# A change to a kernel

A Trainium2 kernel in raw Bass. Each change is traced through the code before it is run; then its result is given, and at the end why.

## The inputs

From the reference program:

~~~python
kernel_name = 'mk_seq_preln_d2_jaxref_r8_7bec94'
~~~

The reference program's inputs, by name, type and shape:

~~~text
L0_attn_hidden_states: float32 [2, 512, 256]
L0_attn_k_cache: float32 [2, 512, 16, 16]
L0_attn_v_cache: float32 [2, 512, 16, 16]
L0_attn_cos: float32 [2, 512, 16]
L0_attn_sin: float32 [2, 512, 16]
L0_attn_Wq: float32 [256, 256]
L0_attn_Wk: float32 [256, 256]
L0_attn_Wv: float32 [256, 256]
L0_attn_Wo: float32 [256, 256]
L0_attn_Wg: float32 [256, 256]
L0_attn_Wb: float32 [256, 16]
L0_attn_conv_wq: float32 [256, 4]
L0_attn_conv_wk: float32 [256, 4]
L0_attn_conv_wv: float32 [256, 4]
L0_attn_norm_w: float32 [16]
L0_ffn_gate_w: float32 [8, 256]
L0_ffn_expert_fc1: float32 [8, 176, 256]
L0_ffn_expert_fc2: float32 [8, 176, 256]
L0_ffn_expert_proj: float32 [8, 256, 176]
L0_ffn_shared_fc1: float32 [704, 256]
L0_ffn_shared_fc2: float32 [704, 256]
L0_ffn_shared_proj: float32 [256, 704]
L0_ffn_shared_gate_w: float32 [1, 256]
L1_attn_Wqkv: float32 [256, 2560]
L1_attn_Wo: float32 [2048, 256]
L1_ffn_gate_w: float32 [16, 256]
L1_ffn_w_gate: float32 [16, 176, 256]
L1_ffn_w_up: float32 [16, 176, 256]
L1_ffn_w_down: float32 [16, 256, 176]
~~~

## The kernel

This version passes the check below. Parts that the changes do not touch are left out, as marked.

~~~python
from contextlib import ExitStack
import numpy as np
import concourse.bass as bass
from concourse import mybir
P = 128
BATCH, SEQ, DIM = 2, 512, 256
TOK = BATCH * SEQ
NT = TOK // P
KD = DIM // P
HALF = TOK // 2
EPS = 1e-5
H0, D0, CONV = 16, 16, 4
CH = 16
NCH = SEQ // CH
HH = P // D0
# ... lines 16 to 41 left out
    def by(self, instruction, k=1):
        self.n += k
        return instruction.then_inc(self.sem, k)
def build(nc, io):
    ctx = ExitStack()
    with ctx:
# ... lines 48 to 51 left out
        bank = [ctx.enter_context(nc.psum_tensor(f"bank{i}", [P, 512], F32)) for i in range(8)]
# ... lines 53 to 55 left out
        ident = sb("ident", [P, P])
# ... lines 57 to 84 left out
        class Norm:
# ... lines 86 to 103 left out
            def act(self, act):
                for half in range(2):
                    tiles = slice(half * 4, half * 4 + 4)
                    act.wait_ge(ln_mv.sem, 4 * half + 4)
                    nc.scalar.activation(std[:, tiles], mv[:, tiles, 1], ACT.Sqrt, bias=eps_ln[:]).then_inc(ln_std, 1)
                for q in range(2 * KD):
                    half, k = q // KD, q % KD
                    act.wait_ge(ln_tp, q + 1)
                    nc.scalar.copy(xnT[:, k, half * HALF:(half + 1) * HALF], bank[q][:]).then_inc(ln_xT, 1)
            def pe(self, pe):
                for q in range(2 * KD):
                    half, k = q // KD, q % KD
                    pe.wait_ge(ln_xn, 4 * (half + 1))
                    for j in range(4):
                        mm = nc.tensor.transpose(bank[q][:, j * P:(j + 1) * P],
                                                 xn[:, half * 4 + j, k * P:(k + 1) * P], ident[:])
                    mm.then_inc(ln_tp, 1)
        norm = Norm()
        rest = make_rest(nc, io, sem, sb, arena, bank, dict(
            x_sb=x_sb, xn=xn, xnT=xnT, ident=ident, causal_t=causal_t, stats=stats, mv=mv, std=std, rstd=rstd,
            eps_ln=eps_ln, warm=warm, rw=rw, tri=tri, w0=w0, s_xres=s_xres, s_const=s_const, n_const=n_const,
            ln_st=ln_st, ln_mv=ln_mv, ln_rs=ln_rs, ln_std=ln_std, ln_xn=ln_xn, ln_tp=ln_tp, ln_xT=ln_xT))
        attn0 = make_attn0(nc, io, sem, sb, arena, bank, rest, dict(
            warm=warm, xnT=xnT, xn=xn, ident=ident, headmask=headmask, w0=w0, wo0=wo0, conv_w=conv_w, norm_w=norm_w,
# ... lines 128 to 131 left out
        def _(sp):
            for j in range(2):
                sp.dma_start(x_sb[:, 2 * j:2 * j + 2, :], io["x"][:, 2 * j:2 * j + 2, :]).then_inc(s_x[j].sem, 16)
            sp.dma_start(ident[:], io["ident"]).then_inc(s_id.sem, 16)
# ... lines 136 to 153 left out
        def _(act):
            act.wait_ge(s_eps, 2)
            nc.scalar.activation(warm[:, 1:2], warm[:, 0:1], ACT.Sqrt)
# ... lines 157 to 170 left out
def make_rest(nc, io, sem, sb, arena, bank, g):
    warm, spare = g["warm"], iter(range(2, 10))
    x_sb, xn, xnT, ident, causal_t, stats, mv, std, rstd, eps_ln, rw, tri, w0 = (
        g[n] for n in ("x_sb", "xn", "xnT", "ident", "causal_t", "stats", "mv", "std", "rstd", "eps_ln", "rw", "tri", "w0"))
# ... lines 175 to 189 left out
    qr, rt, ru, on, oT = (at(16912 + SEQ * i, SEQ) for i in range(5))
# ... lines 191 to 319 left out
    class Rest:
# ... lines 321 to 328 left out
        def ln_std(self, act, e):
            sl = 2 * (e % 4)
            act.wait_ge(ln_mv.sem, NT + 2 * e + 2)
            nc.scalar.activation(std[:, sl:sl + 2], mv[:, sl:sl + 2, 1], ACT.Sqrt, bias=eps_ln[:]).then_inc(ln_std, 1)
# ... lines 333 to 342 left out
        def ln_turn(self, pe, e):
            pe.wait_ge(ln_xn, NT + 2 * e + 2)
            for k in range(KD):
                for i, n in enumerate(LN[e]):
                    mm = nc.tensor.transpose(LN_BANK[e][:, (2 * k + i) * P:(2 * k + i + 1) * P],
                                             xn[:, n, k * P:(k + 1) * P], ident[:])
            mm.then_inc(ln_tp, 1)
        def ln_evac(self, act, e):
# ... lines 351 to 358 left out
            nc.scalar.copy(dst, src).then_inc(ln_xT, 1)
# ... lines 360 to 372 left out
        def route_a(self, dve, r):
# ... lines 374 to 378 left out
            nc.vector.tensor_tensor(c.lg[:], ps, c.sm[:, 0, :].unsqueeze(2).to_broadcast([P, 4, E]),
# ... lines 380 to 388 left out
        def route_b1(self, dve, r):
# ... lines 390 to 394 left out
            step(dve, nc.vector.tensor_tensor(c.ex[:], c.ex[:], c.sm[:, 1, :].unsqueeze(2).to_broadcast([P, 4, E]), ALU.mult))
            p_i = c.ex.unsqueeze(3).to_broadcast([P, 4, E, E])
            p_j = c.ex.unsqueeze(2).to_broadcast([P, 4, E, E])
            step(dve, nc.vector.tensor_tensor(c.gt[:], p_j, p_i, ALU.is_gt))
            step(dve, nc.vector.tensor_tensor(c.eq[:], p_j, p_i, ALU.is_equal))
        def route_b2(self, dve, r):
# ... lines 401 to 403 left out
            step(dve, nc.vector.tensor_tensor(eqf, eqf, tri[s][:].unsqueeze(1).to_broadcast([P, 4, E * E]), ALU.mult))
# ... lines 405 to 420 left out
        def cw_turn(self, pe, r):
            s, _, bk = RT[r]
            pe.wait_ge(s_cw, r - 1)
            for l in range(4):
                mm = nc.tensor.transpose(bk[0:MOE_GATES[s], l * P:(l + 1) * P], scr[r].cw[:, l, :], ident[:])
            mm.then_inc(s_ct, 1)
        def cw_evac(self, act, r):
            s, _, bk = RT[r]
            act.wait_ge(s_ct, r - 1)
            nc.scalar.copy(cwT[0:MOE_GATES[s], r % 2, :], bk[0:MOE_GATES[s], :]).then_inc(s_cwT, 1)
        def places(self, pe, r):
# ... lines 432 to 440 left out
            for l in range(3):
                mm = nc.tensor.matmul(bk[:, o + E * (l + 1):o + 32].rearrange("p (t e) -> p t e", e=E), ones[:],
                                      dp.mk[:, r, l:l + 1, :].to_broadcast([P, 3 - l, E]),
                                      start=False, stop=(r == 0 and l == 2), skip_group_check=True)
            if r == 1:
                mm = nc.tensor.matmul(bk[:, o:o + 32].rearrange("p (t e) -> p t e", e=E), ones[:],
                                      dp.mks[:, 0:1, :].to_broadcast([P, 4, E]), start=False, stop=True, skip_group_check=True)
# ... lines 448 to 451 left out
        def place_read(self, dve, r):
            dve.wait_ge(s_pf, r + 1)
            ps = bank[7][:, 32 * r:32 * r + 32].rearrange("p (t e) -> p t e", e=8)
            nc.vector.tensor_tensor(dp.pos[:, r, :, :], ps, c_base[:].unsqueeze(1).to_broadcast([P, 4, 8]),
# ... lines 456 to 472 left out
        def block_table(self, dve):
            E, step = MOE[0][0], self.step
            bc = lambda a: a.unsqueeze(1).to_broadcast([P, E, E])
            step(dve, nc.vector.tensor_tensor(dp.over, bank[7][:, 64:64 + E].unsqueeze(2).to_broadcast([P, E, E]), bc(c_edge[:]),
# ... lines 477 to 481 left out
            row = c_row[:].unsqueeze(2).to_broadcast([P, NB, E])
            step(dve, nc.vector.tensor_tensor(dp.ge, row, dp.ce.unsqueeze(1).to_broadcast([P, NB, E]), ALU.is_ge))
            step(dve, nc.vector.tensor_reduce(dp.ej, dp.ge, AX.X, ALU.add))
            step(dve, nc.vector.tensor_tensor(dp.ge, dp.ge, dp.nb.unsqueeze(1).to_broadcast([P, NB, E]), ALU.mult))
# ... lines 486 to 491 left out
        def place_back(self, dve):
# ... lines 493 to 496 left out
            step(dve, nc.vector.tensor_tensor(v(dp.gp), v(dp.pos), dp.dl.unsqueeze(1).to_broadcast([P, 8, E]), ALU.add))
# ... lines 498 to 505 left out
        def block_turn(self, pe, j):
# ... lines 507 to 511 left out
            for k in range(KD):
                mm = nc.tensor.transpose(b_x[:, k * P:(k + 1) * P], xg[:, j % 3, k * P:(k + 1) * P], ident[:])
# ... lines 514 to 528 left out
        def block_hidden(self, pe, j):
# ... lines 530 to 534 left out
            for q in range(2):
                mm = nc.tensor.transpose(b_h[0:HB, q * P:(q + 1) * P], bh[:, j % 2, q * HB:(q + 1) * HB], ident[:])
# ... lines 537 to 547 left out
        def block_x(self, act, j):
# ... lines 549 to 551 left out
            nc.scalar.copy(xgT[:, j % 2, :, :], b_x[:, 0:DIM].rearrange("p (k n) -> p k n", k=KD)).then_inc(s_bxe, 1)
# ... lines 553 to 557 left out
        def block_y(self, act, j):
# ... lines 559 to 561 left out
            nc.scalar.copy(yo[:, j % 3, :], b_yb[:, 0:DIM]).then_inc(s_bye, 1)
# ... lines 563 to 609 left out
        def load_cb(self, sp, M):
# ... lines 611 to 614 left out
            for a, b, e in pieces[M]:
                src = cw_dram[2 * s + half, e:e + 1, c0:c0 + n].to_broadcast([b - a, n])
# ... lines 617 to 621 left out
        def sp(self, sp, attn0):
            sp.wait_ge(attn0.s_ft, 8)
# ... lines 624 to 627 left out
            zeros = attn0.zeros.unsqueeze(1).to_broadcast([P, 13, DIM])
# ... lines 629 to 690 left out
        def pool(self, pool):
# ... lines 692 to 717 left out
            for n in range(NH):
                pool.wait_ge(s_ex, n + 1)
                for o, gap in ((0, 512), (P_OFF[3], P)):
                    blocks = pr[:, o:o + 2 * gap].rearrange("p (a n) -> p a n", a=2)[:, :, 0:P]
                    nc.gpsimd.tensor_tensor(blocks, blocks, causal_t[:].unsqueeze(1).to_broadcast([P, 2, P]),
# ... lines 723 to 827 left out
        def turn(self, pe, n):
            for pair in range(2):
                pe.wait_ge(s_on, n * 2 + 1 + pair)
                for t in range(2):
                    o = (pair * 2 + t) * P
                    mm = nc.tensor.transpose(b_o[pair][:, t * P:(t + 1) * P], on[:, o:o + P], ident[:])
# ... lines 834 to 985 left out
        def v_evac(self, act, grp, src):
            act.wait_ge(s_v, grp + 1)
            nc.scalar.copy(v[:, grp, :, 0:DH], src[:].rearrange("p (k d) -> p k d", k=KT)).then_inc(s_ve, 1)
        def act(self, act, attn0):
            attn0.act_std(act, 3)
            self.ln_std(act, 2)
            for M in range(F0B):
                self.silu(act, M)
                if M == 1:
                    attn0.act_turn(act, 3)
                    self.ready(ACT.Sqrt)
# ... lines 997 to 1018 left out
            for M in range(F0B + 1, F0END):
                self.silu(act, M)
                if M == F0END - 4:
                    self.ready(ACT.Sqrt)
                    self.ln_std(act, 4)
                if M == F0END - 3:
                    self.ready(ACT.Sqrt)
# ... lines 1026 to 1091 left out
        def rotate(self, dve, name, src, dst):
# ... lines 1093 to 1095 left out
            nc.vector.tensor_tensor(rt[0:hd, :], src[hd:P, :], sinT[hd:P, :], ALU.mult).then_inc(s_rot, 1)
            nc.vector.tensor_tensor(rt[hd:P, :], src[0:hd, :], sinT[0:hd, :], ALU.mult).then_inc(s_rot, 1)
            nc.vector.tensor_tensor(ru, src[:], cosT, ALU.mult).then_inc(s_rot, 1)
            dve.wait_ge(s_rot, 3 * r + 3)
            nc.vector.tensor_tensor(dst, rt, ru, ALU.add).then_inc(s_qr, 1)
# ... lines 1101 to 1106 left out
        def dve(self, dve, attn0):
# ... lines 1108 to 1168 left out
            for n in range(NH):
# ... lines 1170 to 1186 left out
                for pair in range(2):
# ... lines 1188 to 1191 left out
                    nc.vector.tensor_tensor(on[:, pair * 2 * P:(pair + 1) * 2 * P].rearrange("p (t d) -> p t d", t=2),
                                            o[:, :, 0:DH],
                                            rc[:, 2 * pair:2 * pair + 2].unsqueeze(2).to_broadcast([P, 2, DH]),
# ... lines 1195 to 1248 left out
def make_attn0(nc, io, sem, sb, arena, bank, rest, g):
    xnT, xn, ident, headmask, w0, wo0, conv_w, norm_w = (
        g[n] for n in ("xnT", "xn", "ident", "headmask", "w0", "wo0", "conv_w", "norm_w"))
# ... lines 1252 to 1256 left out
    rt = at(0, 4096).rearrange("p (n h x) -> p n h x", n=NT, h=H0)
# ... lines 1258 to 1261 left out
    XO = 10240 + 2 * XYW
    comp = at(XO, 4096).rearrange("p (y j u) -> p y j u", y=2, j=CH)
    kc = at(XO + 4096, 2048).rearrange("p (a t) -> p a t", a=KD)
    vc = at(XO + 6144, 2048).rearrange("p (a t) -> p a t", a=KD)
    ftc = at(XO + 4096, 4096).rearrange("p (u y r) -> p u y r", u=P, y=2)
# ... lines 1267 to 1272 left out
    aul = at(XO + 14372, 2048).rearrange("p (j c i) -> p j c i", j=CH, c=8)
    pul = at(XO + 8192, 2048).rearrange("p (j c i) -> p j c i", j=CH, c=8)
    ful = [at(XO + 14372 + 2048 * (1 + y), 2048).rearrange("p (r c j) -> p r c j", r=CH, c=8) for y in range(2)]
# ... lines 1276 to 1283 left out
    hdiag = sb("hdiag", [P, 4, D0])
# ... lines 1285 to 1288 left out
    beta = sb("beta", [P, P])
    kn = sb("kn", [P, P])
    rkn = w0f[:, 1280:1408]
    warm = g["warm"]
    wn = sb("wn", [P, P])
    wz = sb("wz", [P, P])
# ... lines 1295 to 1302 left out
    hmc = lambda h: headmask[:, h * D0:h * D0 + 1]
    hm8 = headmask[:].rearrange("p (h x) -> p h x", x=D0)[:, :, 0]
# ... lines 1305 to 1311 left out
    s_siv = sem("a0_siv")
# ... lines 1313 to 1318 left out
    s_w = sem("a0_w")
    s_wt = sem("a0_wt")
    s_wul = sem("a0_wul")
    s_srk = sem("a0_srk")
# ... lines 1323 to 1328 left out
    s_ua = sem("a0_ua")
    s_uz = sem("a0_uz")
    s_el = sem("a0_el")
    s_qz = sem("a0_qz")
    s_qx = sem("a0_qx")
    s_kt = sem("a0_kt")
    s_rk = sem("a0_rk")
    s_vt = sem("a0_vt")
    s_rv = sem("a0_rv")
    s_kqm = sem("a0_kqm")
    s_kqe = sem("a0_kqe")
    s_g = sem("a0_g")
    s_ge = sem("a0_ge")
    s_ft = sem("a0_ft")
    s_fta = sem("a0_fta")
    s_sda = sem("a0_sda")
    s_sdd = sem("a0_sdd")
    s_sdp = sem("a0_sdp")
    s_xy = sem("a0_xy")
    s_xya = sem("a0_xya")
    s_xyd = sem("a0_xyd")
    s_sz = sem("a0_sz")
    s_seed = sem("a0_seed")
    s_sh = [sem(f"a0_sh{h}") for h in range(2)]
    s_uo = [sem(f"a0_uo{h}") for h in range(2)]
    s_uba = [sem(f"a0_uba{h}") for h in range(2)]
    s_ubd = [sem(f"a0_ubd{h}") for h in range(2)]
    s_su = [sem(f"a0_su{h}") for h in range(2)]
    s_oe = [sem(f"a0_oe{h}") for h in range(2)]
    s_fsq = sem("a0_fsq")
    s_fss = sem("a0_fss")
    s_fsd = sem("a0_fsd")
    s_fri = sem("a0_fri")
    s_fy = sem("a0_fy")
    s_ftt = sem("a0_ftt")
    s_fte = sem("a0_fte")
    s_fo = sem("a0_fo")
    s_one = sem("a0_one")
# ... lines 1367 to 1373 stand in the diff
    b_ft = (bank[4], bank[5], bank[7])
    early = bank[0:4]
    def fi_of(i):
        t, b, hh = i // 4, i // 2 % 2, i % 2
        return t, b, hh
    def xy_bank(i):
        return b_xy if i >= 4 else early[i]
    def xy_at(c, q):
        u, v, e = c // 4 % 2, c // 2 % 2, c % 2
        o = c // 8 % 2 * XYW + v * 2112 + u * 1056 + e * 512 + q * P
        return xyf[:, o:o + P]
    def place_c(c):
        return c // 2 % 2 * 4 + c // 4 * 2 + c % 2
    def xy_to(i, y, v):
        t, b, hh = fi_of(i)
        o = t % 2 * XYW + v * 2112 + 2 * hh * P + b * 64 + 32 * (y ^ v)
        return bass.AP(xyf.tensor, xyf.offset + o, [list(xyf.ap[0]), [P, 2], [528, 4], [1, CH]])
    def xy_x(i):
        t, b, hh = fi_of(i)
        o = t % 2 * XYW + 2 * hh * P + b * 64
        return bass.AP(xyf.tensor, xyf.offset + o, [list(xyf.ap[0]), [P, 2], [2112 + 32, 2], [528, 4], [1, CH]])
    def xy_from(i, y):
        return xy_bank(i)[:].rearrange("p (q y v c i) -> p q y v c i", q=2, y=2, v=2, c=4)[:, :, y, :, :, :]
    el_t, el_z, el_n = {}, {}, 0
    for m in range(CH + 2):
        el_n += (m < CH - 1) + (1 <= m - 2)
        if m < CH - 1:
            el_n += 1
            el_t[m] = el_n
        if 1 <= m - 2:
            el_n += 1
            el_z[m - 2] = el_n
    class Attn0:
        def __init__(self):
            self.s_ft, self.s_xy, self.s_xyd, self.s_sh, self.s_oe = s_ft, s_xy, s_xyd, s_sh, s_oe
            self.s_sz, self.zeros = s_sz, place[:].rearrange("p h x -> p (h x)")
        def sp(self, sp):
            sp.wait_ge(s_qz, 1)
            sp.wait_ge(s_siq, KD)
            for q in range(4):
                for j in range(4):
                    o = q % 2 * 64 + j * D0
                    sp.dma_start(qx[32 * j:32 * j + D0, q, :], qc[o:o + D0, q // 2, :]).then_inc(s_qx, 16)
        def pe(self, pe):
# ... lines 1418 to 1434 left out
            def betas():
                for n in range(NT):
                    for k in range(KD):
                        mm = nc.tensor.matmul(bank[0][:, n * H0:(n + 1) * H0], xnT[:, k, n * P:(n + 1) * P],
                                              w0[:, B_, k, ::D0], start=(k == 0), stop=(k == KD - 1),
                                              skip_group_check=True)
                mm.then_inc(s_b, 1)
            def sums(src, ready, dst, done):
                for a in range(KD):
                    pe.wait_ge(ready, a + 1)
                    for n in range(NT):
                        mm = nc.tensor.matmul(dst[:, n * H0 + a * 8:n * H0 + a * 8 + 8], src[:, a, n * P:(n + 1) * P],
# ... lines 1447 to 1458 left out
                        pe.wait_ge(s_pe, 12)
                    for y, src in enumerate((kc, qc)):
                        for r in range(4):
                            o = b * SEQ + t * P + (r if y == 0 else r % 2 * 2 + r // 2) * 32
                            mm = nc.tensor.matmul(bank[4 + gi % 4][r * 32:(r + 1) * 32, y * 256:(y + 1) * 256],
                                                  src[:, a, o:o + 32],
                                                  kbd[e % 3][:, b, 2 * r:2 * r + 2, :, :].rearrange("p c h j -> p (c h j)"),
                                                  start=True, stop=True, skip_group_check=True)
                    mm.then_inc(s_gr, 1)
            def turn_k(i):
                for j in range(4):
                    m = 4 * i + j
                    n, a = m // 2, m % 2
                    mm = nc.tensor.transpose(bank[1 + i % 2][:, j * P:(j + 1) * P], kc[:, a, n * P:(n + 1) * P], ident[:])
                mm.then_inc(s_kt, 1)
            grams(0, 0)
            grams(0, 1)
            betas()
            sums(sq[0], s_sqk, bank[3], s_ssk)
            grams(0, 2)
            grams(0, 3)
            pe.wait_ge(s_bs, 1)
            for i in range(4):
                grams(1, i)
                if i >= 2:
                    pe.wait_ge(s_rk, i - 1)
                turn_k(i)
            pe.wait_ge(s_w, 5)
            nc.tensor.transpose(bank[3][:, 0:P], wn[:], ident[:]).then_inc(s_wt, 1)
            for i in range(8):
                y, j0 = i // 4, 4 * (i % 4)
                if i == 0:
                    pe.wait_ge(s_cmp, 16)
                if i == 4:
                    pe.wait_ge(s_ua, 1)
                if i > 4:
                    pe.wait_ge(s_ua, i - 3)
# ... lines 1496 to 1501 stand in the diff
                    pe.wait_ge(s_uz, 3)
                if u == 1:
                    pe.wait_ge(s_uz, 4)
                if u >= 2:
                    pe.wait_ge(s_kqe, u - 1)
                for a in range(KD):
                    for b in range(BATCH):
                        o = b * SEQ + u * 64
                        mm = nc.tensor.matmul(bank[6 + u % 2][b * 64:(b + 1) * 64, a * 256:(a + 1) * 256],
                                              kc[:, a, o:o + 64], place[:].rearrange("p h x -> p (h x)"),
                                              start=True, stop=True, skip_group_check=True)
# ... lines 1513 to 1527 stand in the diff
                for j in range(2):
                    n = 2 * i + j
                    for k in range(KD):
                        mm = nc.tensor.matmul(bank[4 + i % 2][:, j * DIM:(j + 1) * DIM], xnT[:, k, n * P:(n + 1) * P],
                                              w0[:, G_, k, :], start=(k == 0), stop=(k == KD - 1), skip_group_check=True)
                mm.then_inc(s_g, 1)
            for i in range(8):
                y, r0 = i % 2, i // 2 * 4
                if i == 0:
                    pe.wait_ge(s_ge, 4)
                pe.wait_ge(s_el, el_z[r0 + 3] if y else el_t[r0 + 2])
# ... lines 1539 to 1545 stand in the diff
                t, b, hh = fi_of(i)
                n = b * 4 + t
                if i == 0:
# ... lines 1549 to 1555 stand in the diff
                pe.wait_ge(s_sdd, i + 1)
                pe.wait_ge(s_sdp, i + 1)
                for hq in range(2):
                    for h in range(4):
                        mm = nc.tensor.matmul(xy_bank(i)[h * 32:(h + 1) * 32, hq * 256:(hq + 1) * 256],
                                              rt[:, n, hh * 8 + hq * 4 + h, :],
                                              ftbd[i % 3][:, hq * 4 + h, :, :, :].rearrange("p y c r -> p (y c r)"),
                                              start=True, stop=True, skip_group_check=True)
                mm.then_inc(s_xy, 1)
            for i in range(4):
                units(i)
            pe.wait_ge(s_seed, 1)
            for h in range(2):
                nc.tensor.matmul(sacc[h][:, 0:256], ident[:], seed, start=True, stop=False, skip_group_check=True)
            for c in range(NCH):
                t, c8, par, u, s = c // 8, c % 8, c % 2, c // 4, c // 2 % 2
                if c8 == 0:
                    pe.wait_ge(s_xya, 4 * t + 4)
                    pe.wait_ge(s_xyd, 4 * t + 4)
                for h in range(2):
                    pe.wait_ge(s_sh[h], c + 1)
                    if par == 0 and c >= 4:
                        pe.wait_ge(s_oe[h], c // 2 - 1)
                    for j in range(2):
                        hq = 2 * h + j
                        mm = nc.tensor.matmul(uo[h][s][:, j * P:(j + 1) * P],
                                              xy_at(c, hq), sh[:, hq, :],
                                              start=(par == 0 and j == 0), stop=(par == 1), skip_group_check=True)
                    mm.then_inc(s_uo[h], 1)
                if par == 0 and c < 24:
                    units(4 + c // 2)
                if t and c8 == 4:
                    self.fin_turn(pe, t - 1)
                if t and c8 == 5:
                    self.fin_out(pe, t - 1)
                if c in (18, 26):
                    pe.wait_ge(s_xres.sem, t - 1)
                    rest.ln_turn(pe, t - 2)
# ... lines 1594 to 1606 left out
        def fin_turn(self, pe, t):
# ... lines 1608 to 1611 left out
            for j in range(4):
                mm = nc.tensor.transpose(b_fin[:, j * P:(j + 1) * P], fsq[:, j * P:(j + 1) * P], ident[:])
# ... lines 1614 to 1622 left out
        def act(self, act):
            act.wait_ge(s_pz, 3)
            def pads(t):
                for b in range(BATCH):
                    for a in range(KD):
                        q = t * 4 + b * 2 + a
                        act.wait_ge(s_pp, q + 1)
                        nc.scalar.copy(pad[t][:, a, b, CONV - 1:PADW], bank[4 + q % 4][:]).then_inc(s_pe, 1)
# ... lines 1631 to 1640 left out
            def cme(gi):
# ... lines 1642 to 1644 left out
                act.wait_ge(s_w, 1)
# ... lines 1646 to 1655 left out
                        qc[:, a, :].rearrange("p (n v u x) -> p n v u x", n=NT, v=2, u=2)[:, :, :, u, :],
                        qpre[:, a, :].rearrange("p (n u v x) -> p n v u x", n=NT, v=2, u=2)[:, :, :, u, :],
                        ACT.Silu)
                ins.then_inc(s_siq, 1)
            def silu_v(a):
                act.wait_ge(s_cvv, 4 * (a + 1))
                nc.scalar.activation(vc[:, a, :], vc[:, a, :], ACT.Silu).then_inc(s_siv, 1)
            pads(0)
            nc.scalar.activation(warm[:, 1:2], warm[:, 0:1], ACT.Silu)
            pads(1)
            silu_k(0)
            silu_k(1)
            act.wait_ge(s_sik, 1)
            kb(0)
            silu_q(0)
            pads(2)
            kb(1)
            silu_q(1)
            act.wait_ge(s_sik, 2)
            for a in range(KD):
                nc.scalar.activation(sq[0][:, a, :], kc[:, a, :], ACT.Square).then_inc(s_sqk, 1)
            kb(2)
            for e in range(8):
                cme(2 * e)
                cme(2 * e + 1)
                if e + 3 < 8:
                    kb(e + 3)
                if e == 1:
                    act.wait_ge(s_siq, 2)
                    for a in range(KD):
                        for u in range(2):
                            ins = nc.scalar.activation(
                                sq[1][:, a, :].rearrange("p (n u v x) -> p n u v x", n=NT, v=2, u=2)[:, :, u, :, :],
                                qc[:, a, :].rearrange("p (n v u x) -> p n v u x", n=NT, v=2, u=2)[:, :, :, u, :],
                                ACT.Square)
                        ins.then_inc(s_sqq, 1)
                if e == 2:
                    act.wait_ge(s_b, 1)
# ... lines 1694 to 1699 stand in the diff
                    act.wait_ge(s_pz, 6)
                for jj in range(4):
                    j = 4 * i + jj
# ... lines 1703 to 1736 stand in the diff
            def xye(i):
                act.wait_ge(s_xy, i + 1)
                if i == 0:
                    act.wait_ge(s_sz, 1)
                if i >= 8:
                    act.wait_ge(s_uo[0], 8 * (i // 4 - 1))
                    act.wait_ge(s_uo[1], 8 * (i // 4 - 1))
                nc.scalar.copy(xy_x(i), xy_from(i, 0)).then_inc(s_xya, 1)
            for i in range(4):
                spread(i)
            for i in range(4):
                xye(i)
            spread(4)
            act.wait_ge(s_one, 1)
            for c in range(NCH):
                t, c8, par, u, s = c // 8, c % 8, c % 2, c // 4, c // 2 % 2
                if c < NCH - 1:
                    for h in range(2):
                        act.wait_ge(s_uo[h], c + 1)
                        if c == 0:
                            act.wait_ge(s_sz, 2)
                        if c >= 1:
                            act.wait_ge(s_su[h], c)
                        rows = slice(s * 32, s * 32 + 32)
                        src = uo[h][s][rows, 0:256].rearrange("p (j b n) -> p j b n", j=2, b=2)[:, :, 0, :]
                        dst = ub[s][rows, 2 * h:2 * h + 2, 0:64]
                        if par:
                            ins = nc.scalar.activation(dst, src, ACT.Copy, scale=evod[rows, 1:2])
                        else:
                            ins = nc.scalar.copy(dst, src)
                        ins.then_inc(s_uba[h], 1)
                if c == NCH - 1:
                    rest.exps(act, 0)
                if par:
                    for h in range(2):
                        act.wait_ge(s_uo[h], c + 1)
                        if c8 == 1 and t >= 2:
                            act.wait_ge(s_fy, 2 * (t - 2) + 1)
                        for b in range(BATCH):
                            o = b * 64 + (1 - s) * 32
                            pr = c8 // 2
                            ins = nc.scalar.copy(
# ... lines 1779 to 1795 left out
        def act_std(self, act, t):
            act.wait_ge(s_fss, 2 * t + 2)
            nc.scalar.activation(fst[1], fst[0], ACT.Sqrt).then_inc(s_fsd, 1)
        def act_turn(self, act, t):
            act.wait_ge(s_ftt, t + 1)
            nc.scalar.copy(fyt, b_fin[:]).then_inc(s_fte, 1)
        def pool(self, pool):
            for t in range(3):
                pool.memset(pad[t][:, :, :, 0:CONV - 1], 0.0).then_inc(s_pz, 1)
            pool.memset(xyf, 0.0).then_inc(s_sz, 1)
            pool.memset(place[:], 0.0).then_inc(s_pz, 1)
            pool.wait_ge(s_pz, 4)
            pool.wait_ge(s_cst.sem, g["n_cst"])
            pool.wait_ge(g["s_id"].sem, 16)
            nc.gpsimd.tensor_copy(place[:, :, 0:D0], ident[:].rearrange("p (h d) -> p h d", d=D0)).then_inc(s_one, 1)
            for e in range(8):
                a, t = e // 4, e % 4
                pool.wait_ge(s_sik, a + 1)
                if e >= 3:
                    pool.wait_ge(s_gr, 2 * (e - 3) + 2)
                for h in KBP:
                    ins = nc.gpsimd.tensor_scalar(
                        kbd[e % 3][:, :, :, h, :],
                        kc[:, a, :].rearrange("p (b t c j) -> p b t c j", b=BATCH, t=4, c=8)[:, :, t, :, :],
                        hmc(h), 1.0, ALU.mult, ALU.mult)
                ins.then_inc(s_kbp, 1)
            pool.wait_ge(s_gr, 16)
            pool.memset(ful[0], 0.0).then_inc(s_pz, 1)
            pool.memset(ful[1], 0.0).then_inc(s_pz, 1)
            pool.wait_ge(s_pz, 6)
            for r in range(CH):
                ins = pool.memset(ful[0][:, r, :, r:r + 1], 1.0)
            ins.then_inc(s_pz, 1)
            pool.wait_ge(s_const.sem, n_const)
            for k in range(KD):
                nc.gpsimd.tensor_scalar(wo0[:, k, :], wo0[:, k, :], norm_w[:, 0:1], 1.0, ALU.mult, ALU.mult).then_inc(s_one, 1)
            pool.wait_ge(s_ut, 8)
            pool.memset(at(XO, 4096), 0.0).then_inc(s_qz, 1)
            nc.gpsimd.memset(hdiag[:], 0.0).then_inc(s_pz, 1)
            nc.gpsimd.memset(seed, 0.0).then_inc(s_pz, 1)
            pool.wait_ge(s_pz, 9)
            for h in range(4):
                rows = slice(32 * h, 32 * h + 32)
                nc.gpsimd.memset(hdiag[rows, h, :], 1.0)
                for x in range(4):
                    ins = nc.gpsimd.tensor_copy(seed[rows, x * 64 + h * D0:x * 64 + (h + 1) * D0],
# ... lines 1842 to 1847 stand in the diff
            pool.memset(place[:], 0.0).then_inc(s_sz, 1)
            def spread(i):
                t, b, hh = fi_of(i)
# ... lines 1851 to 1862 stand in the diff
            def finish_sq(t):
                o = fin[t % 2]
                pool.wait_ge(s_oe[0], 4 * t + 4)
                pool.wait_ge(s_oe[1], 4 * t + 4)
                if t:
                    pool.wait_ge(s_ftt, t)
                nc.gpsimd.tensor_tensor(fsq, o, o, ALU.mult).then_inc(s_fsq, 1)
            def finish_y(t):
                o = fin[t % 2]
                pool.wait_ge(s_fri, t + 1)
                ov = o.rearrange("p (n d) -> p n d", d=D0)
                nc.gpsimd.tensor_tensor(fsq.rearrange("p (n d) -> p n d", d=D0), ov,
                                        fst[2].unsqueeze(2).to_broadcast([P, 32, D0]), ALU.mult).then_inc(s_fy, 1)
                pool.wait_ge(s_fy, 2 * t + 1)
                v = fsq.rearrange("p (b c) -> p b c", b=2)
                nc.gpsimd.tensor_tensor(v, v, gate[:].rearrange("p (b t) c -> p b t c", b=2)[:, :, t, :],
                                        ALU.mult).then_inc(s_fy, 1)
            for i in range(NFI):
                spread(i)
                if i >= 8 and i % 4 == 0:
                    finish_sq(i // 4 - 2)
                if i >= 8 and i % 4 == 1:
                    finish_y(i // 4 - 2)
            for t in range(2, 4):
                finish_sq(t)
                finish_y(t)
        def dve(self, dve):
            def tap_op(t, a, tap, xc, sig, base, bs=slice(0, BATCH)):
                src = pad[t][:, a, bs, tap:tap + SEQ]
                dst = xc[:, a, :].rearrange("p (b t) -> p b t", b=BATCH)[:, bs, :]
                w = conv_w[:, t, a, tap:tap + 1]
                if tap == 0:
                    ins = nc.vector.tensor_scalar(dst, src, w, None, ALU.mult)
                else:
                    dve.wait_ge(sig, base + tap)
                    ins = nc.vector.scalar_tensor_tensor(out=dst, in0=src, scalar=w, in1=dst, op0=ALU.mult, op1=ALU.add)
                ins.then_inc(sig, 1)
            dve.wait_ge(s_pz, 3)
            dve.wait_ge(s_cst.sem, g["n_cst"])
            par = headmask[:].rearrange("p (q s x) -> p s q x", s=2, x=D0)[:, :, :, 0]
# ... lines 1903 to 1911 left out
            nc.vector.tensor_reduce(evod[:], par, AX.X, ALU.add).then_inc(s_w, 1)
            def cmp_(gi):
# ... lines 1914 to 1917 left out
                if gi == 0:
                    dve.wait_ge(s_w, 1)
# ... lines 1920 to 1926 left out
            def rke(i):
                dve.wait_ge(s_kt, i + 1)
                n0 = 2 * i
                nc.vector.tensor_tensor(rt[:, n0:n0 + 2, :, 0:D0].rearrange("p n h d -> p (n h) d"),
                                        bank[1 + i % 2][:].rearrange("p (m d) -> p m d", d=D0),
                                        wz[:, n0 * H0:(n0 + 2) * H0].unsqueeze(2).to_broadcast([P, 32, D0]),
                                        ALU.mult).then_inc(s_rk, 1)
            for e in range(8):
# ... lines 1935 to 1938 left out
                tap_op(2, e // 4, e % 4, vc, s_cvv, e // 4 * 4)
                if e == 3:
                    dve.wait_ge(s_ssk, 1)
                    nc.vector.tensor_scalar(qn[:], bank[3][:, 0:P], eps_l2c, None, ALU.add).then_inc(s_w, 1)
                    dve.wait_ge(s_w, 2)
                    nc.vector.reciprocal(rkn[:], qn[:]).then_inc(s_w, 1)
                    dve.wait_ge(s_w, 3)
                    dve.wait_ge(s_bs, 1)
                    nc.vector.tensor_tensor(wn[:], rkn[:], beta[:], ALU.mult).then_inc(s_w, 1)
                    dve.wait_ge(s_w, 4)
                    nc.vector.tensor_scalar(wz[:], wn[:], -1.0, None, ALU.mult).then_inc(s_w, 1)
                    dve.wait_ge(s_w, 5)
                    dve.wait_ge(s_siq, 2)
                if e >= 4:
                    rke(e - 4)
            for i in range(4):
                dve.wait_ge(s_ut, i + 1)
                if i == 0:
                    dve.wait_ge(s_wul, 1)
                nc.vector.tensor_tensor(aul[:, 4 * i:4 * i + 4].rearrange("p j c i -> p j (c i)"),
                                        bank[4 + i][:].rearrange("p (j n) -> p j n", j=4),
                                        wul[:].unsqueeze(1).to_broadcast([P, 4, P]), ALU.mult).then_inc(s_ua, 1)
            dve.wait_ge(s_ua, 4)
            dve.wait_ge(s_pz, 7)
            for m in range(CH + 2):
                i, z = m, m - 2
                if i < CH - 1:
                    n, w = CH - 1 - i, i + 1
                    tt = tmp[0][:, 0:n * 8 * w].rearrange("p (r c j) -> p r c j", r=n, c=8)
                    if m:
                        dve.wait_ge(s_el, el_t[m - 1])
                    nc.vector.tensor_tensor(tt, aul[:, i, :, i + 1:CH].rearrange("p c r -> p r c").unsqueeze(3).to_broadcast([P, n, 8, w]),
                                            ful[0][:, i, :, 0:w].unsqueeze(1).to_broadcast([P, n, 8, w]),
                                            ALU.mult).then_inc(s_el, 1)
                if z >= 1:
                    nz = CH - z
                    tz = tmp[1][:, 0:nz * 8 * z].rearrange("p (r c j) -> p r c j", r=nz, c=8)
                    dve.wait_ge(s_el, el_z[z - 1] if z > 1 else el_t[z - 1])
                    dve.wait_ge(s_uz, z // 4 + 1)
                    nc.vector.tensor_tensor(tz, pul[:, z, :, z:CH].rearrange("p c r -> p r c").unsqueeze(3).to_broadcast([P, nz, 8, z]),
                                            ful[0][:, z, :, 0:z].unsqueeze(1).to_broadcast([P, nz, 8, z]),
                                            ALU.mult).then_inc(s_el, 1)
                if i < CH - 1:
                    dve.wait_ge(s_el, el_t[m] - (1 if z >= 1 else 0) - 0 - (0 if z >= 1 else 1))
                    dst = ful[0][:, i + 1:CH, :, 0:w]
                    nc.vector.tensor_tensor(dst, dst, tt, ALU.subtract).then_inc(s_el, 1)
                if z >= 1:
# ... lines 1986 to 2013 stand in the diff
            def xye(i):
                t, b, hh = fi_of(i)
                n = b * 4 + t
                dve.wait_ge(s_xya, i + 1)
                if i == 0:
                    dve.wait_ge(s_qx, 16 * 16)
                for v in range(2):
                    o = n * P + v * 64
                    ins = nc.vector.tensor_tensor(xy_to(i, 1, v), xy_from(i, 1)[:, :, v, :, :],
                                                  qx[:, 2 * hh:2 * hh + 2, o:o + 64].rearrange("p q (c i) -> p q c i", c=4),
                                                  ALU.add)
                ins.then_inc(s_xyd, 1)
            for i in range(4):
                spread(i)
            dve.wait_ge(s_ssq, 1)
            nc.vector.tensor_scalar(qn[:], bank[6][:, 0:P], eps_l2c, 16e-5, ALU.add, ALU.mult).then_inc(s_w, 1)
            for i in range(4):
                xye(i)
            dve.wait_ge(s_seed, 1)
            for h in range(2):
                nc.vector.tensor_copy(sh[:, 2 * h:2 * h + 2, :].rearrange("p q n -> p (q n)"), seed).then_inc(s_sh[h], 1)
            spread(4)
            for c in range(NCH):
                t, c8, par, u, s = c // 8, c % 8, c % 2, c // 4, c // 2 % 2
                if c < NCH - 1:
                    for h in range(2):
                        dve.wait_ge(s_uo[h], c + 1)
                        if c == 0:
                            dve.wait_ge(s_sz, 2)
                        if c >= 1:
                            dve.wait_ge(s_su[h], c)
                        rows = slice(64 + s * 32, 64 + s * 32 + 32)
                        src = uo[h][s][rows, 0:256].rearrange("p (j b n) -> p j b n", j=2, b=2)[:, :, 1, :]
                        dst = ub[s][rows, 2 * h:2 * h + 2, 64:P]
                        if par:
                            ins = nc.vector.tensor_scalar(dst, src, evod[rows, 1:2], None, ALU.mult)
                        else:
                            ins = nc.vector.tensor_copy(dst, src)
                        ins.then_inc(s_ubd[h], 1)
                    for h in range(2):
                        dve.wait_ge(s_su[h], c + 1)
                        dst = sh[:, 2 * h:2 * h + 2, :].rearrange("p q (b n) -> p (q b) n", b=2)
                        nc.vector.tensor_tensor(dst, sacc[h][:, 0:256].rearrange("p (x n) -> p x n", x=4),
                                                hdiag[:].rearrange("p h d -> p (h d)").unsqueeze(1).to_broadcast([P, 4, 64]),
# ... lines 2058 to 2074 left out
        def fin_ss(self, dve, t):
            dve.wait_ge(s_fsq, t + 1)
            nc.vector.tensor_reduce(fst[2], fsq.rearrange("p (n d) -> p n d", d=D0), AX.X, ALU.add).then_inc(s_fss, 1)
            dve.wait_ge(s_fss, 2 * t + 1)
            nc.vector.scalar_tensor_tensor(out=fst[0].rearrange("p (b h) -> p b h", b=2),
                                           in0=fst[2].rearrange("p (b h) -> p b h", b=2), scalar=1.0 / D0,
# ... lines 2081 to 2090 left out
def layouts(inp):
# ... lines 2092 to 2109 left out
        E, K, F, S = MOE[s]
# ... lines 2111 to 2121 left out
    out["ident"] = np.eye(P, dtype=np.float32)
    out["identb"] = np.eye(P).astype(mybir.dt.np(BF16))
    same = p[:, None] // D0 == p[None, :] // D0
# ... lines 2125 to 2139 left out
    if "attn0" in STAGES:
        ws = [f("L0_attn_Wk"), f("L0_attn_Wq"), f("L0_attn_Wv"), np.repeat(f("L0_attn_Wb"), D0, axis=1),
# ... lines 2142 to 2160 left out
~~~

## The check

Each version is built for the chip and then run in the instruction-level simulator with its race detector on. The run must end, and the outputs must be finite and agree with the reference within bounds. A version can fail by a data race, a semaphore race, a deadlock, NaN or inf, wrong values, a read of memory that it has not written, or a refusal by the build. The simulator fills memory that was never written with NaN and refuses most reads of bytes that still belong to an earlier tile. The race detector takes semaphore waits and drains, with what follows from them, as order. Queue order serves between TensorE's matmuls and transposes, except in the row-tile case below; on another engine it does not order a compute instruction's write after an earlier compute instruction's read, whatever the distance. It also counts as data races, when nothing orders them, two engines on one PSUM bank and 32-partition quadrant, reads included; two matmuls from different row tiles of one tiling mode into one bank and quadrant; and two Pool instructions in which different Q7 cores both read or both write the same 16 partitions, the cores being counted from each operand's start partition. A wait on an engine's compute instruction covers its earlier compute instructions. Most reads of SBUF or PSUM bytes last written under another tensor's name are refused, padding included.

## Change 1, to the kernel above

~~~diff
--- before.py
+++ after.py
@@ -1367,7 +1367,9 @@
     K_, Q_, V_, B_, G_ = range(5)
     NFI = 16
     KBP, KBA = range(0, 4), range(4, 8)
-    SDD, SDA, SDP = range(0, 3), range(3, 5), range(5, 8)
+    def spread_of(i):
+        a, b = (3, 6) if i < 4 else (3, 5)
+        return range(0, a), range(a, b), range(b, 8)
     uo = [[bank[0], bank[1]], [bank[2], bank[3]]]
     sacc = [bank[4], bank[5]]
     b_xy, b_fin = bank[6], bank[7]
@@ -1496,6 +1498,15 @@
                 for j in range(4):
                     mm = nc.tensor.transpose(bank[4 + i % 4][:, j * P:(j + 1) * P], comp[:, y, j0 + j, :], ident[:])
                 mm.then_inc(s_ut, 1)
+            pe.wait_ge(s_rk, 4)
+            pe.wait_ge(s_siv, 2)
+            pe.wait_ge(s_wul, 1)
+            for i in range(4):
+                for j in range(4):
+                    m = 4 * i + j
+                    n, a = m // 2, m % 2
+                    mm = nc.tensor.transpose(bank[i][:, j * P:(j + 1) * P], vc[:, a, n * P:(n + 1) * P], ident[:])
+                mm.then_inc(s_vt, 1)
             pe.wait_ge(s_one, 1)
             for u in range(8):
                 if u == 0:
@@ -1513,15 +1524,6 @@
                 mm.then_inc(s_kqm, 1)
             pe.wait_ge(s_kqe, 8)
             sums(sq[1], s_sqq, bank[6], s_ssq)
-            pe.wait_ge(s_rk, 4)
-            pe.wait_ge(s_siv, 2)
-            pe.wait_ge(s_wul, 1)
-            for i in range(4):
-                for j in range(4):
-                    m = 4 * i + j
-                    n, a = m // 2, m % 2
-                    mm = nc.tensor.transpose(bank[i][:, j * P:(j + 1) * P], vc[:, a, n * P:(n + 1) * P], ident[:])
-                mm.then_inc(s_vt, 1)
             for i in range(4):
                 if i >= 2:
                     pe.wait_ge(s_ge, i - 1)
@@ -1539,7 +1541,7 @@
                 if i >= 3:
                     pe.wait_ge(s_fta, i - 2)
                 for r in range(4):
-                    mm = nc.tensor.transpose(b_ft[i % 3][:, r * P:(r + 1) * P],
+                    mm = nc.tensor.transpose((bank[6] if i == 7 and r >= 2 else b_ft[i % 3])[:, r * P:(r + 1) * P],
                                              ful[y][:, r0 + r, :, :].rearrange("p c j -> p (c j)"), ident[:])
                 mm.then_inc(s_ft, 1)
             def units(i):
@@ -1549,7 +1551,7 @@
                     pe.wait_ge(s_rv, 4)
                     pe.wait_ge(s_fta, 8)
                 if i == 4:
-                    pe.wait_ge(s_w, 7)
+                    pe.wait_ge(s_w, 6)
                 if i >= 5:
                     pe.wait_ge(s_xyd, i)
                 pe.wait_ge(s_sda, i + 1)
@@ -1694,6 +1696,10 @@
                     nc.scalar.activation(beta[:], bank[0][:, 0:P], ACT.Sigmoid).then_inc(s_bs, 1)
             act.wait_ge(s_wt, 1)
             nc.scalar.copy(wul[:], bank[3][:, 0:P]).then_inc(s_wul, 1)
+            act.wait_ge(s_w, 3)
+            nc.scalar.activation(kn[:], rkn[:], ACT.Sqrt).then_inc(s_srk, 1)
+            silu_v(0)
+            silu_v(1)
             for i in range(4):
                 act.wait_ge(s_ut, 5 + i)
                 if i == 0:
@@ -1703,34 +1709,34 @@
                     nc.scalar.copy(ful[1][:, j:CH, :, j].rearrange("p r c -> p c r"),
                                          bank[4 + i][:, jj * P:(jj + 1) * P].rearrange("p (c r) -> p c r", c=8)[:, :, j:CH])
                 nc.scalar.copy(pul[:, 4 * i:4 * i + 4].rearrange("p j c i -> p (j c i)"), bank[4 + i][:]).then_inc(s_uz, 1)
+            for i in range(4):
+                act.wait_ge(s_vt, i + 1)
+                nc.scalar.copy(rt[:, 2 * i:2 * i + 2, :, D0:32].rearrange("p n h d -> p (n h) d"),
+                               bank[i][:].rearrange("p (m d) -> p m d", d=D0)).then_inc(s_siv, 1)
             for u in range(8):
                 act.wait_ge(s_kqm, u + 1)
                 nc.scalar.copy(kq[:, u, :], bank[6 + u % 2][:]).then_inc(s_kqe, 1)
-                if u == 0:
-                    silu_v(0)
-                    silu_v(1)
             for i in range(4):
                 act.wait_ge(s_g, i + 1)
                 nc.scalar.activation(gate[:, 2 * i:2 * i + 2, :].rearrange("p n c -> p (n c)"), bank[4 + i % 2][:],
                                      ACT.Sigmoid).then_inc(s_ge, 1)
-            act.wait_ge(s_w, 3)
-            nc.scalar.activation(kn[:], rkn[:], ACT.Sqrt).then_inc(s_srk, 1)
             for i in range(8):
-                y, r0 = i % 2, i // 2 * 4
+                y, r0, n = i % 2, i // 2 * 4, 2 if i == 7 else 4
                 act.wait_ge(s_ft, i + 1)
-                nc.scalar.copy(ftc[:, :, y, r0:r0 + 4].rearrange("p u r -> p r u"),
-                               b_ft[i % 3][:].rearrange("p (r u) -> p r u", r=4)).then_inc(s_fta, 1)
+                nc.scalar.copy(ftc[:, :, y, r0:r0 + n].rearrange("p u r -> p r u"),
+                               b_ft[i % 3][:, 0:n * P].rearrange("p (r u) -> p r u", r=n)).then_inc(s_fta, 1)
             def spread(i):
                 t, b, hh = fi_of(i)
                 u0 = (b * 4 + t) * 16 + hh * 8
                 if i == 0:
                     act.wait_ge(s_fta, 8)
+                    act.wait_ge(s_el, el_n + 1)
                     act.wait_ge(s_cvv, 8)
                     act.wait_ge(s_ssq, 1)
                 if i >= 3:
                     act.wait_ge(s_xy, i - 2)
                 src = ftc[:, u0:u0 + 8, :, :].rearrange("p u y r -> p (u y) r")
-                for c in SDA:
+                for c in spread_of(i)[1]:
                     ins = nc.scalar.activation(ftbd[i % 3].rearrange("p h y c r -> p (h y) c r")[:, :, place_c(c), :], src,
                                                ACT.Copy, scale=hmc(c))
                 ins.then_inc(s_sda, 1)
@@ -1842,6 +1848,15 @@
                                                 ident[rows, 32 * h + D0:32 * h + 32])
             ins.then_inc(s_seed, 1)
             pool.wait_ge(s_seed, 1)
+            pool.wait_ge(s_rk, 4)
+            pool.wait_ge(s_srk, 1)
+            nc.gpsimd.tensor_tensor(wz[:], kn[:], beta[:], ALU.mult).then_inc(s_srk, 1)
+            pool.wait_ge(s_srk, 2)
+            for i in range(4):
+                pool.wait_ge(s_siv, KD + i + 1)
+                v = rt[:, 2 * i:2 * i + 2, :, D0:32].rearrange("p n h d -> p (n h) d")
+                nc.gpsimd.tensor_tensor(v, v, wz[:, 2 * i * H0:(2 * i + 2) * H0].unsqueeze(2).to_broadcast([P, 32, D0]),
+                                        ALU.mult).then_inc(s_rv, 1)
             pool.wait_ge(s_b, 1)
             pool.wait_ge(s_g, 4)
             pool.memset(ubf, 0.0).then_inc(s_sz, 1)
@@ -1851,12 +1866,13 @@
                 u0 = (b * 4 + t) * 16 + hh * 8
                 if i == 0:
                     pool.wait_ge(s_fta, 8)
+                    pool.wait_ge(s_el, el_n + 1)
                     pool.wait_ge(s_cvv, 8)
                     pool.wait_ge(s_ssq, 1)
                 if i >= 3:
                     pool.wait_ge(s_xy, i - 2)
                 src = ftc[:, u0:u0 + 8, :, :].rearrange("p u y r -> p (u y) r")
-                for c in SDP:
+                for c in spread_of(i)[2]:
                     ins = nc.gpsimd.tensor_scalar(ftbd[i % 3].rearrange("p h y c r -> p (h y) c r")[:, :, place_c(c), :], src,
                                                   hmc(c), 1.0, ALU.mult, ALU.mult)
                 ins.then_inc(s_sdp, 1)
@@ -1986,28 +2002,21 @@
                     dve.wait_ge(s_el, el_z[z] - 1 - (1 if i < CH - 1 else 0))
                     dst = ful[1][:, z:CH, :, 0:z]
                     nc.vector.tensor_tensor(dst, dst, tz, ALU.add).then_inc(s_el, 1)
-            dve.wait_ge(s_rk, 4)
-            dve.wait_ge(s_srk, 1)
-            nc.vector.tensor_tensor(wz[:], kn[:], beta[:], ALU.mult).then_inc(s_w, 1)
-            dve.wait_ge(s_w, 6)
-            for i in range(4):
-                dve.wait_ge(s_vt, i + 1)
-                n0 = 2 * i
-                nc.vector.tensor_tensor(rt[:, n0:n0 + 2, :, D0:32].rearrange("p n h d -> p (n h) d"),
-                                        bank[i][:].rearrange("p (m d) -> p m d", d=D0),
-                                        wz[:, n0 * H0:(n0 + 2) * H0].unsqueeze(2).to_broadcast([P, 32, D0]),
-                                        ALU.mult).then_inc(s_rv, 1)
+            dve.wait_ge(s_ft, 8)
+            nc.vector.tensor_copy(ftc[:, :, 1, CH - 2:CH].rearrange("p u r -> p r u"),
+                                  bank[6][:, 2 * P:].rearrange("p (r u) -> p r u", r=2)).then_inc(s_el, 1)
             def spread(i):
                 t, b, hh = fi_of(i)
                 u0 = (b * 4 + t) * 16 + hh * 8
                 if i == 0:
                     dve.wait_ge(s_fta, 8)
+                    dve.wait_ge(s_el, el_n + 1)
                     dve.wait_ge(s_ssq, 1)
                     dve.wait_ge(s_cvv, 8)
                 if i >= 3:
                     dve.wait_ge(s_xy, i - 2)
                 src = ftc[:, u0:u0 + 8, :, :].rearrange("p u y r -> p (u y) r")
-                for c in SDD:
+                for c in spread_of(i)[0]:
                     ins = nc.vector.tensor_scalar(ftbd[i % 3].rearrange("p h y c r -> p (h y) c r")[:, :, place_c(c), :], src,
                                                   hmc(c), None, ALU.mult)
                 ins.then_inc(s_sdd, 1)
~~~

### Trace

1. Hunks in order.
- H1: `spread_of(i)` replaces `SDD, SDA, SDP`; it changes which engine writes which `c` of `ftbd`.
- H2/H3: the V transposes into `bank[0..3]` (`s_vt`) and their waits on `s_rk`, `s_siv`, `s_wul` move ahead of the `s_kqm` loop.
- H4: the ft transposes with `i == 7`, `r >= 2` go to `bank[6][:, 256:512]`.
- H5: `units(4)` waits `s_w >= 6` instead of 7.
- H6: the Sqrt into `kn`, `silu_v(0)` and `silu_v(1)` move to just after the `wul` copy.
- H7: ScalarE gains four copies `bank[i]` to `rt[..., D0:32]` incrementing `s_siv`; the last ft copy shrinks to `n = 2`; spread waits `s_el >= el_n + 1`.
- H8: Pool writes `wz` (`s_srk`) and scales `rt` in place (`s_rv`).
- H9: Pool spread gains the `s_el` wait.
- H10: VectorE loses its `wz` and `rt` block, gains a copy of `bank[6][:, 256:]` into `ftc`, and gains the `s_el` wait.

2. Spread split. For `i < 4` the ranges are 0..2, 3..5, 6..7; for `i >= 4` they are 0..2, 3..4, 5..7. Every `c` in 0..7 is written once and no range is empty, so `ins` exists before each `then_inc`.

3. `s_w` count. All increments are VectorE's: `evod` 1, `qn` 2, `rkn` 3, `wn` 4, `wz` 5. Previously the `wz` rewrite was 6 and the `qn` op on `bank[6][:, 0:P]` was 7; that op is now 6, matching `pe.wait_ge(s_w, 6)`. Any wait on `s_w` in the lines left out cannot be checked.

4. `s_siv` count. `silu_v` gives 1 and 2, the four copies give 3..6, all from ScalarE. Can TensorE's `wait_ge(s_siv, 2)` be met by a copy? Each copy waits on `s_vt`, which follows that wait, so it cannot. Pool waits 3, 4, 5, 6 for `i` = 0..3, one per copy.

5. `s_srk` count. ScalarE's Sqrt gives 1. Pool waits for 1, increments to 2, then waits for 2. The second increment lies behind the wait for the first, so each wait has a single source.

6. `s_el`. The loop ends at `el_n`; the new copy gives `el_n + 1`. TensorE's largest wait is `el_z[15]` at `i = 7`, which equals `el_n` (set at `m = 17`). The copy waits `s_ft >= 8`, which follows that wait, so the increment cannot stand in for it.

7. Moved V transposes against earlier readers of banks 0..3.
- `bank[1]`, `bank[2]`: read by `rke`, closed by `s_rk >= 4`.
- `bank[0]`: read by the `beta` Sigmoid, closed by `pe.wait_ge(s_bs, 1)`.
- `bank[3]`: read by the `wul` copy, closed by `s_wul >= 1`; the VectorE `qn` read is covered by `s_w >= 5`.
The next writers are `units(0..3)`, behind `s_rv >= 4`. Pool's fourth `s_rv` follows `s_siv >= 6`, the last ScalarE read of `bank[3]`.

8. Deadlock on TensorE/ScalarE. TensorE issues the eight `s_ut` groups, whose printed waits are `s_cmp` and `s_ua`, then waits `s_siv >= 2`. ScalarE reaches `silu_v` after `s_wt`, `s_w >= 3` and `s_cvv >= 8`; the `vc` taps finish in VectorE's `e` loop. ScalarE order is then `s_uz` copies, `s_vt` copies, `kq` copies; TensorE order is `s_ut`, `s_vt`, `s_kqm`. The two orders agree. Pool's new block needs `s_rk`, `s_srk`, `s_siv`, none of which depends on Pool work after that point. No cycle forms in the printed waits.

9. Moved `silu_v` and Sqrt. `vc` is complete at `s_cvv >= 4(a+1)`. `rkn` is read after `s_w >= 3`. `kn` has its own tensor, written before Pool's read through `s_srk >= 1`. `rkn` aliases `w0f[:, 1280:1408]`; any later reuse would lie after the earlier read position as well, so moving the read forward only widens the margin.

10. Pool rewrite of `wz`. The `rke` reads are covered by `pool.wait_ge(s_rk, 4)`; the earlier `wz` write precedes them through `dve.wait_ge(s_w, 5)`. `beta` is ordered by the Sigmoid preceding the Sqrt on ScalarE, covered by `s_srk >= 1`. All operands are SBUF and start at partition 0, so every Q7 core keeps its own 16 partitions. The preceding partition-offset copies are fenced by `pool.wait_ge(s_seed, 1)`. The product `v * kn * beta` equals the removed VectorE result.

11. ScalarE writes into `rt[..., D0:32]`, arena offset 0..4096. Earlier users of those bytes are in lines left out. The copies follow `s_vt`, hence `s_rk >= 4`, and `rke` already wrote the interleaved halves of the same rows. The shapes are 32 × 16 on both sides.

12. The last ft group: does every element of `ftc` get written? `i = 7` gives `y = 1`, `r0 = 12`, `b_ft[1] = bank[5]`. Rows 12 and 13 land in `bank[5][:, 0:256]` and ScalarE copies them; rows 14 and 15 land in `bank[6][:, 256:512]` and VectorE copies them to `CH - 2:CH`. Coverage is complete. The two engines read different banks and write different `r` elements; all three spreads wait for both `s_fta >= 8` and `s_el >= el_n + 1`.

13. `bank[6]` hazards for the new transposes. The `kq` copies out of it are closed by `pe.wait_ge(s_kqe, 8)`. `sums(sq[1], ...)` writes columns 0..127 earlier on the TensorE queue. The Trainium skill, "PSUM — Partial Sum Buffer", states that `first_mm` clears bits and not data over the bank, so those sums survive for the later read. The same page warns that disjoint columns of one bank still collide between engines. VectorE's `qn` read of `bank[6][:, 0:P]` sits after `dve.wait_ge(s_ft, 8)`, so it follows the transposes. Printed ScalarE reads of `bank[6]` resume only at `xye(4)`, after `units(4)`. `units(4)` writes `b_xy` behind `s_w >= 6`, which covers both VectorE reads. Whether left-out lines read `bank[6]` in that window is not visible.

14. VectorE write into `ftc`, which overlays `kc` and `vc` at `XO + 4096`. It follows `s_ft >= 8`, hence all earlier TensorE reads of `kc` and `vc`. ScalarE's `silu_v`, Square and `kb` precede the gate Sigmoids, covered by `pe.wait_ge(s_ge, 4)`. VectorE's own taps on `vc` are covered through `s_siv >= 2` and `s_cvv >= 8`. Pool's `kc` reads precede its memsets, covered by `dve.wait_ge(s_pz, 7)`.

15. Waits dropped from VectorE: `s_rk`, `s_srk`, `s_w >= 6`, `s_vt`. The `qn` rewrite after the `reciprocal` read is closed by `dve.wait_ge(s_w, 3)`. `s_vt >= 4` follows from `s_ft >= 8` by TensorE order. Removed from TensorE before the gate matmuls: nothing, since those waits now come earlier.

16. Weighing. Every traced count matches and every new access has an ordering line. The riskiest one is the transpose pair into `bank[6]` beside the live sums, closed by `dve.wait_ge(s_ft, 8)` before both VectorE reads and by `pe.wait_ge(s_w, 6)` before reuse. The residual risk lies in left-out waits and arena aliases. The forecast is a pass.

Verdict before the run: it passes the check (chance of passing: 77 in 100).

### Result

The version passed the check. It also gave the right result on a Trainium2 chip.

## Why change 1 passed

A near version failed with a data race:

~~~text
PsumBankConflict: PSUM bank conflict (core 0): Activation READ(bank5) and the earlier DVE READ(bank5) both use PSUM bank 5, partitions 0-31, and nothing orders them: the earlier instruction is DVE instruction #164 and engine Activation is only synchronized with DVE instructions through #163.
Prior Instruction I-7547 : DVE TensorCopy wait:S[a0_ft]>=8 out=[dt.float32@arena_set+22814:[[39300, 128], [1, 2], [32, 128]]] in=[dt.float32@bank5_set+256:[[512, 128], [1, 256]]]  update:S[a0_el]++1
Current Instruction I-1608 : ACT TensorCopy wait:S[a0_ft]>=8 out=[dt.float32@arena_set+22812:[[39300, 128], [1, 2], [32, 128]]] in=[dt.float32@bank5_set:[[512, 128], [1, 256]]]  update:S[a0_fta]++1
~~~

From that version to this one:

~~~diff
--- before.py
+++ after.py
@@ -1542,5 +1542,5 @@
                     pe.wait_ge(s_fta, i - 2)
                 for r in range(4):
-                    mm = nc.tensor.transpose(b_ft[i % 3][:, r * P:(r + 1) * P],
+                    mm = nc.tensor.transpose((bank[6] if i == 7 and r >= 2 else b_ft[i % 3])[:, r * P:(r + 1) * P],
                                              ful[y][:, r0 + r, :, :].rearrange("p c j -> p (c j)"), ident[:])
                 mm.then_inc(s_ft, 1)
@@ -2005,5 +2005,5 @@
             dve.wait_ge(s_ft, 8)
             nc.vector.tensor_copy(ftc[:, :, 1, CH - 2:CH].rearrange("p u r -> p r u"),
-                                  b_ft[7 % 3][:, 2 * P:].rearrange("p (r u) -> p r u", r=2)).then_inc(s_el, 1)
+                                  bank[6][:, 2 * P:].rearrange("p (r u) -> p r u", r=2)).then_inc(s_el, 1)
             def spread(i):
                 t, b, hh = fi_of(i)
~~~

The weakest place is the last ft group (`i == 7`), whose evacuation is now split between two engines. ScalarE copies `b_ft[i % 3][:, 0:n * P]`, that is `bank[5][:, 0:256]`, and VectorE copies the other two rows. Both wait only for `s_ft` to reach 8 at that point, so nothing orders one read against the other.

The deciding rule comes from the Trainium skill, "PSUM — Partial Sum Buffer": two engines on one bank and quadrant collide, read against read included, even at disjoint columns. The message applies the same rule. In the near version VectorE read `b_ft[7 % 3][:, 2 * P:]`: I-7547 reads `bank5_set+256`, I-1608 reads `bank5_set`, both behind `S[a0_ft]>=8`.

The passing version writes rows `r >= 2` through `(bank[6] if i == 7 and r >= 2 else b_ft[i % 3])` and VectorE reads `bank[6][:, 2 * P:]`, so each engine has its own bank.

`bank[6]` is free then: `pe.wait_ge(s_kqe, 8)` ends the `kq` reads, both printed VectorE reads follow `dve.wait_ge(s_ft, 8)`, and `pe.wait_ge(s_w, 6)` holds back the overwrite in `units(4)`. ScalarE's next read, `xye(4)`, waits on `s_xy`.

The trace in hindsight. Step 12 decided it: "The two engines read different banks", with step 13 clearing `bank[6]` under the disjoint-columns rule.

Several steps rested on left-out lines: step 3 (other waits on `s_w`), step 9 (any later reuse of `rkn`, treated without a printed line), step 11 (earlier users of `rt`), step 13 (other readers of `bank[6]`) and step 14 (the bodies of `kb` and `silu_k`). The pass with the race detector on settles these for the check; the chip run shows a right result, not the absence of every timing hazard.

To carry over. When one group's PSUM evacuation is split between ScalarE and VectorE behind the same semaphore and nothing orders one read against the other, check that the two reads fall in different banks or quadrants, since disjoint columns do not separate them. Then check the borrowed bank's earlier readers and its next writer.
